# A change to a kernel

A Trainium2 kernel in raw Bass. Each change is traced through the code before it is run; then its result is given, and at the end why.

## The inputs

From the reference program:

~~~python
kernel_name = 'mk_metaformer_d4_conv_nhwc128_r4_5825f9'
~~~

The reference program's inputs, by name, type and shape:

~~~text
x: float32 [32, 16, 16, 32]
L0_conv_w_qkv: float32 [32, 384]
L0_conv_w_out: float32 [128, 32]
L0_conv_b_out: float32 [32]
L0_conv_ln_scale: float32 [32]
L0_ffn_sigma: float32 [16]
L0_ffn_phi: float32 [1024, 16]
L0_ffn_M_u: float32 [4, 3, 32, 32]
L0_ffn_M_phi_plus: float32 [4, 16, 32, 32]
L0_ffn_M_phi_minus: float32 [4, 16, 32, 32]
L0_ffn_log_weights: float32 [4]
L0_ffn_gumbel: float32 [4]
L1_conv_Wa1: float32 [32, 16]
L1_conv_ba1: float32 [16]
L1_conv_Wa2: float32 [32, 16]
L1_conv_ba2: float32 [16]
L1_conv_Wb1: float32 [32, 16]
L1_conv_bb1: float32 [16]
L1_conv_Wb2: float32 [32, 16]
L1_conv_bb2: float32 [16]
L1_conv_ln2_g: float32 [16]
L1_conv_ln2_b: float32 [16]
L1_conv_Wg: float32 [32, 32]
L1_conv_bg: float32 [32]
L1_conv_Wz: float32 [16, 32]
L1_conv_bz: float32 [32]
L1_ffn_W: float32 [32, 32]
L1_ffn_V: float32 [32, 32]
L1_ffn_gamma: float32 [32]
L1_ffn_beta: float32 [32]
L2_conv_W: float32 [9, 32, 32]
L2_ffn_gate_w: float32 [16, 32]
L2_ffn_gate_b: float32 [16]
L2_ffn_weight1: float32 [16, 33, 128]
L2_ffn_weight2: float32 [16, 129, 32]
L3_conv_W: float32 [9, 32, 32]
L3_ffn_W: float32 [32, 32]
L3_ffn_V: float32 [32, 32]
L3_ffn_gamma: float32 [32]
L3_ffn_beta: float32 [32]
~~~

## The kernel

This version passes the check below. Parts that the changes do not touch are left out, as marked.

~~~python
from contextlib import ExitStack
import concourse.bass as bass
from concourse import mybir
F32 = mybir.dt.float32
I32 = mybir.dt.int32
ALU = mybir.AluOpType
ACT = mybir.ActivationFunctionType
AX = mybir.AxisListType.X
P = 128
B, H, W, C = 32, 16, 16, 32
T = H * W
NQ = P // C
G = B // NQ
NT = T // NQ
CH = 4
CW_ = G * T // CH
QH = NT // CH
TC = T // CH
HEADS, DH = 4, 32
KF = 16
FRACS = 4
AR = 3
CT = 16
E, HID, TOPK = 16, 128, 8
TAPS = 9
LN_CONV, LN_TOK = 1e-6, 1e-5
BUSY = {2: 6, 3: 1, 4: 1, 5: 4, 6: 1, 7: 6, 8: 0}
BUSY_ROW = 1
WX_EARLY = [0, 2]
ROW_LN = 7
FILT_FROM = 3
ACT_BD = 3
SWEEPS = 11
SETTLED = 2.0 ** -20
CONSTS = [("centre", P), ("mean32", P), ("ones32", P), ("ident", P), ("quarter", P), ("ones", 1), ("par16", 8)]
W_ATTN = [("wv_t", P), ("wo_bd", P), ("wk", NQ * P), ("wq", NQ * P), ("bout", 1), ("lnsc", 1)]
W_STU = [("phi_cols", T), ("sigma", 1), ("lw", FRACS), ("gum", FRACS)]
W_LATE = [("wa", P), ("wb", P), ("wg", P), ("ab_bias", 4 * CT), ("bg", 1), ("wz", 8 * C), ("wz_rows", P), ("g2", 1),
          ("b2", 1), ("bz", 1),
          ("rwt0", P), ("rvt0", P), ("rgam0", 1), ("rbet0", 1), ("band0", 3 * P),
          ("rwt1", P), ("rvt1", P), ("rgam1", 1), ("rbet1", 1), ("band1", 3 * P),
          ("gwc", NQ * E), ("gb", 1), ("w2b", E)]
def width(parts):
    return sum(n for _, n in parts)
def build(nc, force_steps=False, **d):
    x, out = d["x"], d["out"]
    with ExitStack() as ctx:
        def sb(name, shape, dt=F32):
            return ctx.enter_context(nc.sbuf_tensor(name, shape, dt))
        def sem(name):
            return ctx.enter_context(nc.semaphore(name))
# ... lines 52 to 61 left out
        N_FILT, N_RAW, N_TOEP = (AR + T) * C, FRACS * C * C, (T + T // 2 + T // 4 + T // 8) * C
        arena = sb("arena", [P, N_FILT + N_RAW + N_TOEP])
        bank = ctx.enter_context(nc.psum_tensor("bank", [P, 8, CW_], F32))
        def pack(name, parts):
            tile = sb("sb_" + name, [P, width(parts)])
            at, cols = 0, {}
            for part, n in parts:
                cols[part] = tile[:, at:at + n]
                at += n
            return tile, cols
        consts, c_ = pack("consts", CONSTS)
        centre = c_["centre"]
        mean32 = c_["mean32"]
        ones32 = c_["ones32"]
        ident, ones, quarter = c_["ident"], c_["ones"], c_["quarter"]
        par16 = c_["par16"]
        w_attn, c_ = pack("w_attn", W_ATTN)
# ... lines 79 to 83 left out
        w_stu, c_ = pack("w_stu", W_STU)
        phi_cols = c_["phi_cols"]
        sigma, lw, gum = c_["sigma"], c_["lw"], c_["gum"]
        sig4 = sb("sig4", [P, 1])
        nsig4 = sb("nsig4", [P, 1])
        fw = sb("fw", [P, 8, FRACS])
        filt = arena[:, 0:N_FILT].rearrange("p (t e) -> p t e", e=C)
        SEG_T = [T, T // 2, T // 4, T // 8]
        SEG_AT = [0, T, T + T // 2, T + T // 2 + T // 4]
        toep = arena[:, N_FILT + N_RAW:].rearrange("p (t e) -> p t e", e=C)
        N_DIFF = (2 * QH - 1) * 4 * C
# ... lines 95 to 112 left out
        def S(name):
            if name not in s:
                s[name] = sem(name)
            return s[name]
        bankQ = bank[:, :, :].rearrange("p k (g t) -> p (k g) t", t=T)
        def chunkQ(a, j):
            return a[:, 2 * j:2 * j + 2, :]
        def tokens(a, j):
            return a[:, :, TC * j:TC * j + TC]
        def by_batch(a):
            return a.rearrange("p (g t) -> p g t", g=G)
        def flat(a, j):
            return a[:, j * CW_:(j + 1) * CW_]
        xQf = xQ[:, :, :].rearrange("p g t -> p (g t)")
        xRf = xR[:, :, :].rearrange("p t b -> p (t b)")
        LN_TRI = 3
        LN_RNN = 4
        def grid_cols(a, k):
            return a.rearrange("p (n j) -> p n j", j=W)[:, :, 4 * k:4 * k + 4]
        LN_EPS = [LN_CONV, LN_TOK, LN_TOK, LN_CONV, LN_TOK, LN_CONV, LN_TOK, LN_CONV, LN_TOK]
        def var_bank(i):
            return (4 if i // CH == LN_TRI else 6) + i % 2
        def ln_centre(pe, i, src):
            pe.matmul(bank[:, i % CH, :], centre, src, start=True, stop=True).then_inc(S("ln_centred"), 1)
        def ln_spread(pe, i):
            pe.wait_ge(S("ln_squared"), i + 1)
            if i >= 2:
                pe.wait_ge(S("ln_logged"), i - 1)
            pe.matmul(bank[:, var_bank(i), :], mean32, sq[:, i % 2, :], start=True, stop=True)\
                .then_inc(S("ln_var"), 1)
        def ln_pe(pe, k, src, ready):
            ready(0)
            ln_centre(pe, CH * k, src(0))
            for j in range(CH):
                if j + 1 < CH:
                    ready(j + 1)
                    ln_centre(pe, CH * k + j + 1, src(j + 1))
                ln_spread(pe, CH * k + j)
        def ln_square(act, i):
            act.wait_ge(S("ln_centred"), i + 1)
            if i >= 2:
                act.wait_ge(S("ln_var"), i - 1)
            act.activation(sq[:, i % 2, :], bank[:, i % CH, :], ACT.Square).then_inc(S("ln_squared"), 1)
        def ln_rstd(act, i):
            act.wait_ge(S("ln_var"), i + 1)
            if i >= 2:
                act.wait_ge(S("ln_rstd"), i - 1)
            act.activation(lnv[:, i % 2, :], bank[:, var_bank(i), :], ACT.Ln, bias=LN_EPS[i // CH])\
                .then_inc(S("ln_logged"), 1)
            act.wait_ge(S("ln_logged"), i + 1)
            if i >= 2:
                act.wait_ge(S("ln_applied"), i - 1)
            act.activation(rs[:, i % 2, :], lnv[:, i % 2, :], ACT.Exp, scale=-0.5).then_inc(S("ln_rstd"), 1)
        def ln_act(act, k):
            ln_square(act, CH * k)
            for j in range(CH):
                if j + 1 < CH:
                    ln_square(act, CH * k + j + 1)
                ln_rstd(act, CH * k + j)
        def ln_dve(dve, k, apply=None):
            for j in range(CH):
                i = CH * k + j
                dve.wait_ge(S("ln_rstd"), i + 1)
                if apply is None:
                    dve.tensor_tensor(flat(xn, j), bank[:, j, :], rs[:, i % 2, :], ALU.mult)\
                        .then_inc(S("ln_applied"), 1)
                else:
                    apply(j, i)
        at = [0, attn_scratch]
        def cut(n):
            at[0] += n
            assert at[0] <= (9216 if at[1] is attn_scratch else 24000)
            return at[1][:, at[0] - n:at[0]]
        def buf(n, k=2):
            return cut(n * k).rearrange("p (k n) -> p k n", k=k)
# ... lines 188 to 196 left out
        nkm = cut(32)
        kz = cut(32)
        rkz = cut(32)
        qm = cut(32).rearrange("p (k n) -> p k n", k=2)
        qz = cut(32).rearrange("p (k n) -> p k n", k=2)
        qrz = cut(32).rearrange("p (k n) -> p k n", k=2)
        yb = xR[:, :, :].rearrange("p t b -> p (t b)")
        U = CH * NQ
        XM_END = 12288
        at[:] = [0, arena]
        a_bd = cut(64 * 8 * 16).rearrange("p (m g i) -> p m g i", m=64, g=8)
        ab_pre = cut(2048)
        xm = cut(G * T)
        assert at[0] == XM_END
        xmQ = by_batch(xm)
        a_in = cut(1024)
        b_in = cut(1024)
        a_s = cut(1024)
        b_s = cut(1024)
        zc = cut(1024)
        gate = cut(2048)
        zq = ab_pre[:, 0:1024]
        zn = ab_pre[:, 1024:2048]
        zT = a_bd.rearrange("p m g i -> p (m g i)")[:, 0:1024]
        upd = a_bd.rearrange("p m g i -> p (m g i)")[:, 2048:4096]
        zst = cut(4 * 64).rearrange("p (k n) -> p k n", k=4)
        at[0] = 0
        yS = cut(G * (T + 1)).rearrange("p (g t) -> p g t", g=G)
        yF = cut(G * (T + 1)).rearrange("p (g t) -> p g t", g=G)
        zs = cut(G * T)
        pre = buf(CW_, CH)
        moved = cut(CH + 2)
        bst = cut(CH * 6).rearrange("p (k n) -> p k n", n=6)
        mv = cut(2)
        rst = cut(16)
        at[0] = XM_END
        carry = cut(H * 6 * B).rearrange("p (h w b) -> p h w b", h=H, w=6)
        at[0] = 0
        lg = cut(1024).rearrange("p (j t) -> p j t", j=4)
        ex = cut(1024).rearrange("p (j t) -> p j t", j=4)
        pm = cut(1024).rearrange("p (j t) -> p j t", j=4)
        rep = cut(1024).rearrange("p (j t) -> p j t", j=4)
# ... lines 239 to 244 left out
        moB = cut(4 * C).rearrange("p (j o) -> p j o", o=C)
        assert at[0] + 1024 <= XM_END - G * T
        moD = cut(4 * 256).rearrange("p (j m o) -> p j m o", j=4, m=8)
        ln_src = [lambda j: chunkQ(xQ, j), lambda j: flat(yb, j), lambda j: flat(xRf, j),
                  lambda j: tokens(xQ, j), lambda j: grid_cols(xQf, j), lambda j: flat(xRf, j),
                  lambda j: tokens(xQ, j), lambda j: flat(xRf, j), lambda j: tokens(xQ, j)]
        ACT_PHASES = [(0, 2)] * (CH - 1) + [(0,)]
        ACT_TO_R = [(q, 0) for q in range(NQ)] + [(0, 2), (2, 2)]
        def back(j, q, r):
            return (xQ[C * q:C * q + C, :, TC * j + r:TC * j + TC:NQ],
                    xR[C * r:C * r + C, NT // CH * j:NT // CH * (j + 1), q:B:NQ].rearrange("p t g -> p g t"))
        loads = []
        @block.sync
        def _(sp):
# ... lines 259 to 262 left out
            def load(name, dst, src):
                sp.dma_start(dst, src).then_inc(S(name), 16)
# ... lines 265 to 274 left out
            for n in range(FRACS):
                for r in range(NQ):
                    sp.dma_start(toep[C * r:C * r + C, SEG_AT[n]:SEG_AT[n] + SEG_T[n], :],
                                 filt[C * n:C * n + C, AR - r:AR - r + SEG_T[n], :]).then_inc(S("toep_in"), 16)
            sp.wait_ge(S("stu_ps"), CH)
            load("w_moe", w1[:, :, :], d["w1"].rearrange("e d h -> d e h"))
            load("w_moe", w2[:, :, :], d["w2"][:, 0:HID, :].rearrange("e h o -> h e o"))
# ... lines 282 to 287 left out
            sp.wait_ge(S("stored"), 16 * NQ)
        @block.gpsimd
        def _(pool):
            n = [0]
            def link(ins):
                n[0] += 1
                ins.then_inc(S("pool_step"), 1)
                pool.wait_ge(S("pool_step"), n[0])
            link(pool.memset(wvo[:, :, :], 0.0))
            pool.sem_inc(S("wvo_zero"), 1)
            link(pool.memset(filt[:, 0:AR, :], 0.0))
            pool.sem_inc(S("filt_zero"), 1)
            def q_normalise(u):
                pool.wait_ge(S("q_weight"), u + 1)
                if u >= 3:
                    pool.wait_ge(S("attn_ps"), u - 2)
                link(pool.tensor_tensor(qn[:, u % 3, :], qe[:, u % 2, :], qw[:, u % 2, :], ALU.mult))
                pool.sem_inc(S("q_norm"), 1)
            for u in range(U):
                q_normalise(u)
                if u < FRACS - 1:
                    pool.wait_ge(S("wm_scaled"), u + 2)
                    m = wm_raw[:, u + 1, :]
                    link(pool.tensor_tensor(m, m, wm_raw[:, u, :], ALU.add))
                if u == FRACS - 2:
                    pool.sem_inc(S("wm_seg"), 1)
                    pool.wait_ge(S("sig4"), 1)
                    link(pool.tensor_scalar(phi_cols[0:32, :], phi_cols[0:32, :], sig4[0:32, :], None, ALU.mult))
                    link(pool.tensor_scalar(phi_cols[32:64, 0:T:2], phi_cols[32:64, 0:T:2], sig4[32:64, :], None, ALU.mult))
                    link(pool.tensor_scalar(phi_cols[32:64, 1:T:2], phi_cols[32:64, 1:T:2], nsig4[32:64, :], None, ALU.mult))
                    pool.sem_inc(S("phi_cols"), 1)
            xr4 = xR[:, :, :].rearrange("p (h w) b -> p h w b", w=4)
            def add_rows(i):
                for j in range(CH):
                    pool.wait_ge(S("row_done"), H * i + 4 * j + 4)
                    rows = xr4[:, 4 * j:4 * j + 4]
                    link(pool.tensor_tensor(rows, rows, carry[:, 4 * j:4 * j + 4, 1:5, :], ALU.add))
                    pool.sem_inc(S("back_sum"), 1)
            def add_states(i):
                def add(j):
                    link(pool.tensor_tensor(chunkQ(xnQ, j), chunkQ(xQ, j), yF[:, 2 * j:2 * j + 2, 1:T + 1], ALU.add))
                if i == 1:
                    pool.wait_ge(S("back_v"), 2 * CH)
                    pool.wait_ge(S("back_a"), 2 * CH)
                for j in range(CH):
                    pool.wait_ge(S(f"sweep_y{i}"), CH * (SWEEPS - 1) + j + 1)
                    add(j)
                pool.wait_ge(S("verdict"), i + 1)
                by_steps = pool.value_load(unsettled[0:1, i:i + 1], min_val=0, max_val=1)
                with pool.If(by_steps != 0):
                    pool.wait_ge(S("y_final"), i + 1)
                    for j in range(CH):
                        pool.tensor_tensor(chunkQ(xnQ, j), chunkQ(xQ, j), yF[:, 2 * j:2 * j + 2, 1:T + 1], ALU.add)\
                            .then_inc(S(f"x_again{i}"), 1)
                        pool.wait_ge(S(f"x_again{i}"), j + 1)
                pool.sem_inc(S(f"x_rnn{i}"), 1)
            pool.wait_ge(S("x_tri"), CH)
            link(pool.memset(carry[:, :, 0, :], 0.0))
            link(pool.memset(carry[:, :, 5, :], 0.0))
            pool.sem_inc(S("edges"), 1)
            add_states(0)
            add_rows(0)
            add_rows(1)
            add_states(1)
        @block.tensor
        def _(pe):
            mm = pe.matmul
            def full(ps, lhsT, rhs):
                return mm(ps, lhsT, rhs, start=True, stop=True)
            def keep_busy(n, k, cols=CW_):
                for _ in range(n):
                    full(bank[:, k, 0:cols], ident, consts[:, 0:cols])
            pe.wait_ge(S("consts_in"), 16)
            ln_pe(pe, 0, ln_src[0], lambda j: pe.wait_ge(S("xq_in"), j + 1))
            def filters(m):
                if m == 0:
                    pe.wait_ge(S("phi_cols"), 1)
                    pe.wait_ge(S("wm_seg"), 1)
                else:
                    pe.wait_ge(S("filt_sb"), m)
                for e in (2 * m, 2 * m + 1):
                    last = full(bank[:, 1, (e % 2) * T:(e % 2 + 1) * T],
                                wm_raw.rearrange("p f (d e) -> p (f d) e", e=C)[:, :, e], phi_cols)
                last.then_inc(S("filt_ps"), 1)
            pe.wait_ge(S("w_attn_in"), 16)
            pe.wait_ge(S("ln_logged"), CH)
            full(bank[:, 6, 0:P], wv_t, wo_bd).then_inc(S("wvo_ps"), 1)
            def attn_proj(u):
                j, q = divmod(u, NQ)
                pe.wait_ge(S("ln_applied"), j + 1)
                if u == 0:
                    pe.wait_ge(S("ln_applied"), CH)
                    pe.wait_ge(S("wvo"), 1)
                if u >= 2:
                    pe.wait_ge(S("k_exp"), u - 1)
                full(bank[:, 5 * (u % 2), :], wk[:, q, :], flat(xn, j)).then_inc(S("k_ps"), 1)
                if u >= 1:
                    pe.wait_ge(S("q_shift"), u)
                full(bank[:, 2, :], wq[:, q, :], flat(xn, j)).then_inc(S("q_ps"), 1)
                if u >= 1:
                    pe.wait_ge(S("v_sb"), u)
                for i in range(4):
                    last = full(bank[:, 4, i * P:(i + 1) * P], xn[:, j * CW_ + i * P:j * CW_ + (i + 1) * P],
                                wvo[:, q, :])
                last.then_inc(S("v_ps"), 1)
            def attn_mid(u):
                pe.wait_ge(S("k_exp"), u + 1)
                if u >= 1:
                    pe.wait_ge(S("k_rows"), u)
                for i in range(4):
                    last = pe.transpose(bank[:, 3, i * P:(i + 1) * P], kE[:, u % 2, i * P:(i + 1) * P], ident)
                last.then_inc(S("k_tr"), 1)
            def attn_ctx(u):
                pe.wait_ge(S("k_rows"), u + 1)
                pe.wait_ge(S("v_sb"), u + 1)
                if u >= 1:
                    pe.wait_ge(S("ctx_sb"), u)
                for g in range(2):
                    for h in range(2):
                        i = 2 * g + h
                        last = mm(bank[:, 6, g * P:(g + 1) * P], kN[:, u % 2, i * P:(i + 1) * P],
                                  vo[:, u % 2, i * P:(i + 1) * P], start=(h == 0), stop=(h == 1))
                last.then_inc(S("ctx_ps"), 1)
            def attn_out(u):
                j, q = divmod(u, NQ)
                pe.wait_ge(S("ctx_sb"), u + 1)
                pe.wait_ge(S("q_norm"), u + 1)
                if j >= 1:
                    pe.wait_ge(S("attn_y"), j)
                for g in range(2):
                    last = full(bank[C * q:C * q + C, 7, g * T:(g + 1) * T], cwt[:, u % 3, g, :],
                                qn[:, u % 3, g * T:(g + 1) * T])
                last.then_inc(S("attn_ps"), 1)
            for i in range(U + 3):
                if i < U:
                    attn_proj(i)
                if 0 <= i - 1 < U:
                    attn_mid(i - 1)
                if i >= FILT_FROM:
                    filters(i - FILT_FROM)
                if 0 <= i - 2 < U:
                    attn_ctx(i - 2)
                if 0 <= i - 3 < U:
                    attn_out(i - 3)
            ln_pe(pe, 1, ln_src[1], lambda j: pe.wait_ge(S("attn_y"), CH))
            keep_busy(BUSY[2], 4)
            pe.wait_ge(S("xr_v"), 1)
            pe.wait_ge(S("xr_a"), 1)
            ln_pe(pe, 2, ln_src[2], lambda j: None)
            pe.wait_ge(S("toep_in"), 16 * FRACS * NQ)
            pe.wait_ge(S("ln_applied"), 3 * CH)
            def lag(seg, m):
                return toep[:, SEG_AT[seg] + 4 * m:SEG_AT[seg] + 4 * m + 4, :]
            def onto(k, lo, hi, lhs, cols, at, start=False, stop=False, **kw):
                return mm(bank[:, k, lo * B:hi * B], lhs, cols[:, at * B:(at + hi - lo) * B], start=start, stop=stop, **kw)
            for seg, lo, hi in ((3, 0, 8), (2, 8, 16), (1, 16, 32)):
                for m in range(hi):
                    t0 = max(lo, m)
                    last = onto(4 + lo // 16, t0 % 16, t0 % 16 + hi - t0, lag(seg, m), xn, t0 - m,
                                start=(m == 0 and seg != 2), stop=(m == hi - 1), skip_group_check=(seg >= 2))
                if hi % 16 == 0:
                    last.then_inc(S("stu_ps"), 1)
            pe.wait_ge(S("stu_halves"), 3)
            for n, m in enumerate([QH] + [m for m in range(1, 2 * QH) if m != QH]):
                lo, hi = max(0, m - QH), min(QH, m)
                last = onto(3, lo, hi, lag(0, m + QH), x01, lo + QH - m, start=(n == 0), stop=(n == 2 * QH - 2))
            last.then_inc(S("both_ps"), 1)
            for k, first, diff in ((6, 2 * QH, diff12), (7, 3 * QH, diff32)):
                for m in range(first - QH):
                    lo = max(0, m + 2 * QH - first)
                    onto(k, lo, QH, lag(0, m), xn, first + lo - m, start=(m == 0))
                    for j, bk, m_centre, m_spread in ((0, 6, 4, 8), (1, 7, 2, 6), (2, 7, 14, 18)):
                        if k == bk and m == m_centre:
                            pe.wait_ge(S("x_stu"), j + 1)
                            ln_centre(pe, CH * LN_TRI + j, tokens(xQ, j))
                        if k == bk and m == m_spread:
                            ln_spread(pe, CH * LN_TRI + j)
                for m in range(1, 2 * QH):
                    lo, hi = max(0, m - QH), min(QH, m)
                    onto(k, lo, hi, diff[:, 4 * (m - 1):4 * m, :], xn, (QH if k == 6 else 0) + lo + QH - m)
                pe.wait_ge(S("both_sb"), 1)
                mm(bank[:, k, :], ident, both, start=False, stop=True).then_inc(S("stu_ps"), 1)
            keep_busy(BUSY[3], 6)
            pe.wait_ge(S("x_stu"), CH)
            ln_centre(pe, CH * LN_TRI + CH - 1, tokens(xQ, CH - 1))
            ln_spread(pe, CH * LN_TRI + CH - 1)
            pe.wait_ge(S("w_late_in"), 16)
            pe.wait_ge(S("ln_applied"), 4 * CH)
            for k in range(2):
                for m in range(16):
                    cols = (xnH[:, m, :, :].rearrange("p g w -> p (g w)") if k == 0
                            else xmQ.rearrange("p g (h w) -> p (g h) w", w=W)[:, :, m])
                    last = full(bank[:, 4 * k + m // 4, (m % 4) * P:(m % 4 + 1) * P], cols, [wa, wb][k])
                last.then_inc(S("ab_ps"), 1)
            pe.wait_ge(S("a_pre"), 1)
            for j in range(CH):
                last = full(bank[:, j, :], wg, flat(xm, j))
            last.then_inc(S("gate_ps"), 1)
            pe.wait_ge(S("b_pre"), 1)
            pe.wait_ge(S("a_bd"), 2)
            pe.wait_ge(S("b_s"), 1)
            for m in range(64):
                last = full(bank[:, 4 + m // 32, (m % 32) * 16:(m % 32 + 1) * 16],
                            a_bd[:, m, :, :], b_s[:, m * 16:(m + 1) * 16])
            last.then_inc(S("z_ps"), 1)
            full(bank[:, 6, 0:1], wz_rows, b2).then_inc(S("bz_ps"), 1)
            pe.wait_ge(S("z_n"), 1)
            pe.wait_ge(S("bz2"), 1)
            for m in range(8):
                last = pe.transpose(bank[:, 6 + m // 4, (m % 4) * P:(m % 4 + 1) * P], zn[:, m * P:(m + 1) * P],
                                    ident)
            last.then_inc(S("z_tr"), 1)
            pe.wait_ge(S("z_t"), 1)
            pe.wait_ge(S("wz_g"), 1)
            pe.wait_ge(S("gate"), 1)
            for jj in range(16):
                for q in range(NQ):
                    last = full(bank[C * q:C * q + C, jj // 4, (jj % 4) * P:(jj % 4 + 1) * P], wz[:, jj % 8, :],
                                zT[:, (2 * q + jj // 8) * P:(2 * q + jj // 8 + 1) * P])
                if jj % 4 == 3:
                    last.then_inc(S("tri_ps"), 1)
            ln_pe(pe, LN_RNN, ln_src[LN_RNN], lambda k: pe.wait_ge(S("x_tri"), k + 1))
            def wx(i, k, j):
                pe.wait_ge(S("ln_applied"), CH * k + j + 1)
                full(bank[:, j, :], rwt[i], flat([xn, xm][i], j)).then_inc(S("wx_ps"), 1)
            def rnn(i, k):
                for j in range(WX_EARLY[i], CH):
                    wx(i, k, j)
                pe.wait_ge(S("bn_mean_in"), i + 1)
                full(bank[:, 4, 0:1], quarter, mv[:, 0:1]).then_inc(S("bn_mean"), 1)
                full(bank[:, 5, 1:2], rvt[i], rst[:, 12:13])
                pe.wait_ge(S("bn_var_in"), i + 1)
                full(bank[:, 5, 0:1], quarter, rst[:, 2:3]).then_inc(S("bn_var"), 1)
                for n in range(1, SWEEPS):
                    for j in range(CH):
                        if n == 1:
                            pe.wait_ge(S("bn_v"), i + 1)
                        pe.wait_ge(S(f"sweep_y{i}"), CH * (n - 1) + j + 1)
                        full(bank[:, 4 + j, :], rvt[i], yS[:, 2 * j:2 * j + 2, 0:T])\
                            .then_inc(S(f"sweep_ps{i}"), 1)
                pe.wait_ge(S("settled_rows"), i + 1)
                full(bank[0:1, 0, 0:1], moved[:, CH + 1:CH + 2], ones[:, 0:1]).then_inc(S("settled_sum"), 1)
                pe.wait_ge(S("verdict"), i + 1)
                by_steps = pe.value_load(unsettled[0:1, i:i + 1], min_val=0, max_val=1)
                zt = zs.rearrange("p (g t) -> p g t", g=G)
                with pe.If(by_steps != 0):
                    with pe.Fori(0, T // 2) as t2:
                        for k2 in range(2):
                            mm(bank[:, 6 + k2, 0:G], ident, zt[:, :, bass.ds(t2 * 2 + k2, 1)], start=True, stop=False)
                            pe.wait_ge(S(f"y_step{i}"), t2 * 2 + (k2 + 1))
                            mm(bank[:, 6 + k2, 0:G], rvt[i], yF[:, :, bass.ds(t2 * 2 + k2, 1)],
                               start=False, stop=True).then_inc(S(f"v_step{i}"), 1)
            def scan(i, k):
                keep_busy(BUSY[k], [5, 0][i])
                pe.wait_ge(S("xr_v"), 2 + i)
                pe.wait_ge(S("xr_a"), 2 + i)
                ln_pe(pe, k, ln_src[k], lambda j: None)
                def centre_next(j):
                    pe.wait_ge(S("back_v"), CH * i + j + 1)
                    pe.wait_ge(S("back_a"), CH * i + j + 1)
                    ln_centre(pe, CH * (k + 1) + j, tokens(xQ, j))
                for h in range(1, H):
                    pe.wait_ge(S("row_done"), H * i + h)
                    for w in range(3):
                        last = mm(bank[:, 4 + h % 2, 0:P], band[i][:, w, :], carry[:, h - 1, w:w + 4, :],
                                  start=(w == 0), stop=(w == 2))
                    last.then_inc(S("row_ps"), 1)
# ... lines 555 to 615 left out
        def _(act):
            n = [0]
            def link(ins):
                n[0] += 1
                ins.then_inc(S("act_step"), 1)
                act.wait_ge(S("act_step"), n[0])
            def lnexp():
                act.preload_act_table_set("natural_log_exp_and_others")
# ... lines 624 to 628 left out
            act.wait_ge(S("w_stu_in"), 16)
            link(act.activation(sig4[0:64, :], sigma[0:64, :], ACT.Ln))
            link(act.activation(sig4[0:64, :], sig4[0:64, :], ACT.Exp, scale=0.25))
            act.activation(nsig4[32:64, :], sig4[32:64, :], ACT.Copy, scale=-1.0).then_inc(S("sig4"), 1)
            act.wait_ge(S("wvo_ps"), 1)
            act.wait_ge(S("wvo_zero"), 1)
            for q in range(NQ):
                rows = slice(C * q, C * q + C)
                last = act.activation(wvo[rows, q, :], bank[rows, 6, 0:P], ACT.Copy, scale=DH ** -0.5 / T)
            last.then_inc(S("wvo"), 1)
            def a_k(u):
                act.wait_ge(S("k_max"), u + 1)
                if u >= 2:
                    act.wait_ge(S("k_tr"), u - 1)
                for g in range(2):
                    last = act.activation(kE[:, u % 2, g * T:(g + 1) * T], bank[:, 5 * (u % 2), g * T:(g + 1) * T], ACT.Exp,
                                          bias=nkm[:, 2 * u + g:2 * u + g + 1],
                                          accum_out=kz[:, 2 * u + g:2 * u + g + 1])
                last.then_inc(S("k_exp"), 1)
            def a_v(u):
                act.wait_ge(S("v_ps"), u + 1)
                if u >= 2:
                    act.wait_ge(S("ctx_ps"), u - 1)
                act.activation(vo[:, u % 2, :], bank[:, 4, :], ACT.Copy).then_inc(S("v_sb"), 1)
            def a_q(u):
                act.wait_ge(S("q_shift"), u + 1)
                if u >= 2:
                    act.wait_ge(S("q_norm"), u - 1)
                act.activation(qe[:, u % 2, :], qs[:, u % 2, :], ACT.Exp).then_inc(S("q_exp"), 1)
            def a_kn(u):
                act.wait_ge(S("k_tr"), u + 1)
                if u >= 2:
                    act.wait_ge(S("ctx_ps"), u - 1)
                act.activation(kN[:, u % 2, :], bank[:, 3, :], ACT.Copy).then_inc(S("k_rows"), 1)
            def a_y(j):
                act.wait_ge(S("attn_ps"), NQ * (j + 1))
                act.activation(flat(yb, j), bank[:, 7, :], ACT.Identity, bias=bout).then_inc(S("attn_y"), 1)
            def a_filters(m):
                act.wait_ge(S("filt_ps"), m + 1)
                act.activation(filt[:, AR:, 2 * m:2 * m + 2].rearrange("p t e -> p e t"),
                               bank[:, 1, :].rearrange("p (e t) -> p e t", e=2), ACT.Copy).then_inc(S("filt_sb"), 1)
            for i in range(U + 3):
                if i == 1:
                    act.wait_ge(S("w_spec_in"), 32)
                    act.wait_ge(S("fw_done"), 1)
                    for n_ in range(FRACS):
                        act.activation(wm_raw[:, n_, :], wm_raw[:, n_, :], ACT.Copy, scale=fw[:, 7, n_:n_ + 1])\
                            .then_inc(S("wm_scaled"), 1)
                if i < U:
                    a_k(i)
                if 0 <= i - 1 < U:
                    a_kn(i - 1)
                if i < U:
                    a_v(i)
                    a_q(i)
                if i >= FILT_FROM:
                    a_filters(i - FILT_FROM)
                if i >= 3 and (i - 3) % NQ == NQ - 1:
                    a_y((i - 3) // NQ)
            ln_act(act, 1)
            def to_layout_r(k, dep, v):
                act.wait_ge(S(dep), v)
                for q in range(NQ):
                    for r in range(NQ):
                        if (q, r) in ACT_TO_R:
                            last = act.activation(
                                xR[C * r:C * r + C, :, q:B:NQ].rearrange("p t g -> p g t"),
                                (by_batch(xn) if dep == "x_rnn0" else xQ)[C * q:C * q + C, :, r:T:NQ], ACT.Copy)
                last.then_inc(S("xr_a"), 1)
            to_layout_r(0, "x_attn", CH)
            ln_act(act, 2)
            act.wait_ge(S("both_ps"), 1)
            act.activation(both, bank[:, 3, :], ACT.Copy).then_inc(S("both_sb"), 1)
            for i in range(CH * LN_TRI, CH * LN_TRI + CH):
                ln_square(act, i)
                ln_rstd(act, i)
            def sigmoids():
                act.preload_act_table_set("sigmoid_and_others")
            sigmoids()
            act.wait_ge(S("a_in"), 1)
            act.activation(a_s[:, :], a_in[:, :].rearrange("p (h m) -> p m h", h=16), ACT.Sigmoid).then_inc(S("a_s"), 1)
            act.wait_ge(S("b_in"), 1)
            act.activation(b_s[:, :], b_in[:, :].rearrange("p (h m) -> p m h", h=16), ACT.Sigmoid).then_inc(S("b_s"), 1)
            act.wait_ge(S("a_s"), 1)
            for g in range(ACT_BD):
                last = act.activation(a_bd[:, :, g, :], a_s.rearrange("p (m i) -> p m i", i=16), ACT.Copy,
                                      scale=par16[:, g:g + 1])
            last.then_inc(S("a_bd"), 1)
            act.wait_ge(S("gate_ps"), 1)
            act.activation(gate[:, :], bank[:, 0:4, :], ACT.Sigmoid, bias=bg).then_inc(S("gate"), 1)
            lnexp()
            act.wait_ge(S("z_c"), 1)
            act.activation(zq[:, :], zc[:, :], ACT.Square).then_inc(S("z_sq"), 1)
            act.wait_ge(S("z_var"), 1)
            link(act.activation(zst[:, 2, :], zst[:, 1, :], ACT.Ln, bias=LN_TOK, scale=1.0 / CT))
            act.activation(zst[:, 3, :], zst[:, 2, :], ACT.Exp, scale=-0.5).then_inc(S("z_rstd"), 1)
            act.wait_ge(S("z_tr"), 1)
            act.activation(zT[:, :], bank[:, 6:8, :], ACT.Copy).then_inc(S("z_t"), 1)
            ln_act(act, LN_RNN)
            def rnn(i, k):
                act.wait_ge(S("bn_v"), i + 1)
                link(act.activation(rst[:, 5:6], rst[:, 10:11], ACT.Ln, bias=LN_TOK))
                act.activation(rst[:, 6:7], rst[:, 5:6], ACT.Exp, scale=-0.5).then_inc(S("bn_rstd"), 1)
                sigmoids()
                for j in range(CH):
                    act.wait_ge(S("z_in"), CH * i + j + 1)
                    act.activation(yS[:, 2 * j:2 * j + 2, 1:T + 1], flat(zs, j).rearrange("p (g t) -> p g t", g=2),
                                   ACT.Sigmoid, bias=rst[:, 11:12]).then_inc(S(f"sweep_y{i}"), 1)
                for n in range(1, SWEEPS):
                    y = yF if n == SWEEPS - 1 else yS
                    for j in range(CH):
                        act.wait_ge(S(f"sweep_pre{i}"), CH * (n - 1) + j + 1)
                        act.activation(y[:, 2 * j:2 * j + 2, 1:T + 1], pre[:, j, :].rearrange("p (g t) -> p g t", g=2),
                                       ACT.Sigmoid).then_inc(S(f"sweep_y{i}"), 1)
                act.wait_ge(S("verdict"), i + 1)
                by_steps = act.value_load(unsettled[0:1, i:i + 1], min_val=0, max_val=1)
                with act.If(by_steps != 0):
                    act.sem_inc(S(f"y_step{i}"), 1)
                    with act.Fori(0, T // 2) as t2:
                        for k2 in range(2):
                            act.wait_ge(S(f"v_step{i}"), t2 * 2 + (k2 + 1))
                            act.activation(yF[:, :, bass.ds(t2 * 2 + (k2 + 1), 1)], bank[:, 6 + k2, 0:G],
                                           ACT.Sigmoid).then_inc(S(f"y_step{i}"), 1)
                    act.wait_ge(S(f"y_step{i}"), T + 1)
                act.sem_inc(S("y_final"), 1)
            def scan_back(i, k):
                for j in range(CH):
                    act.wait_ge(S("back_sum"), CH * i + j + 1)
                    for q in range(NQ):
                        for r in ACT_PHASES[j]:
                            last = act.activation(*back(j, q, r), ACT.Copy)
                    last.then_inc(S("back_a"), 1)
                    if j == CH - 1:
                        ln_rstd(act, CH * (k + 1) + j - 1)
                    ln_square(act, CH * (k + 1) + j)
                    if j != CH - 2:
                        ln_rstd(act, CH * (k + 1) + j)
# ... lines 766 to 774 left out
            act.wait_ge(S("xtok_ps"), 1)
            act.activation(xtok.rearrange("p g h n -> p (g h n)"), bank[:, 0:4, :].rearrange("p k n -> p (k n)"), ACT.Copy).then_inc(S("xtok"), 1)
            act.preload_act_table_set("gelu_and_others")
            act.wait_ge(S("hid_ps"), 1)
# ... lines 779 to 785 left out
        def _(dve):
            n = [0]
            def link(ins):
                n[0] += 1
                ins.then_inc(S("dve_step"), 1)
                dve.wait_ge(S("dve_step"), n[0])
# ... lines 792 to 798 left out
            link(dve.tensor_tensor(fw[:, 0, :], lw, gum, ALU.add))
            dve.tensor_reduce(out=fw[:, 2, 0:1], in_=fw[:, 0, :], axis=AX, op=ALU.max, negate=True).then_inc(S("fw_z"), 1)
            dve.wait_ge(S("fw_exp"), 1)
            link(dve.reciprocal(fw[:, 2, 2:3], fw[:, 2, 1:2]))
            link(dve.tensor_scalar(fw[:, 3, :], fw[:, 1, :], fw[:, 2, 2:3], None, ALU.mult))
            link(dve.tensor_reduce(out=fw[:, 2, 3:4], in_=fw[:, 3, :], axis=AX, op=ALU.max))
            link(dve.tensor_scalar(fw[:, 4, :], fw[:, 3, :], fw[:, 2, 3:4], None, ALU.is_equal))
            link(dve.memset(fw[:, 5, :], 0.0))
            for f in range(1, FRACS):
                link(dve.tensor_tensor(fw[:, 5, f:f + 1], fw[:, 5, f - 1:f], fw[:, 4, f - 1:f], ALU.max))
            link(dve.tensor_tensor(fw[:, 4, :], fw[:, 4, :], fw[:, 5, :], ALU.is_gt))
            link(dve.tensor_tensor(fw[:, 6, :], fw[:, 4, :], fw[:, 3, :], ALU.subtract))
            dve.tensor_tensor(fw[:, 7, :], fw[:, 6, :], fw[:, 3, :], ALU.add).then_inc(S("fw_done"), 1)
            def v_k(u):
                dve.wait_ge(S("k_ps"), u + 1)
                dve.tensor_reduce(out=nkm[:, 2 * u:2 * u + 2],
                                  in_=bank[:, 5 * (u % 2), :].rearrange("p (g t) -> p g t", g=2),
                                  axis=AX, op=ALU.max, negate=True).then_inc(S("k_max"), 1)
            def v_q(u):
                dve.wait_ge(S("q_ps"), u + 1)
                link(dve.tensor_reduce(out=qm[:, u % 2, :], in_=bank[:, 2, :].rearrange("p (k r) -> p k r", r=32),
                                       axis=AX, op=ALU.max, negate=True, apply_transpose=True))
                link(dve.transpose(qb[:, u % 2, :].rearrange("p (k r) -> p k r", r=32),
                                   qm[:, u % 2, :].rearrange("p (k o) -> p k o", o=1).to_broadcast([P, 16, 32])))
                if u >= 2:
                    dve.wait_ge(S("q_exp"), u - 1)
                dve.tensor_tensor(qs[:, u % 2, :], bank[:, 2, :], qb[:, u % 2, :], ALU.add).then_inc(S("q_shift"), 1)
            def v_qw(u):
                dve.wait_ge(S("q_exp"), u + 1)
                link(dve.tensor_reduce(out=qz[:, u % 2, :], in_=qe[:, u % 2, :].rearrange("p (k r) -> p k r", r=32),
                                       axis=AX, op=ALU.add, apply_transpose=True))
                link(dve.reciprocal(qrz[:, u % 2, :], qz[:, u % 2, :]))
                if u >= 2:
                    dve.wait_ge(S("q_norm"), u - 1)
                dve.transpose(qw[:, u % 2, :].rearrange("p (k r) -> p k r", r=32),
                              qrz[:, u % 2, :].rearrange("p (k o) -> p k o", o=1).to_broadcast([P, 16, 32]))\
                    .then_inc(S("q_weight"), 1)
            def v_ctx(u):
                link(dve.reciprocal(rkz[:, 2 * u:2 * u + 2], kz[:, 2 * u:2 * u + 2]))
                dve.wait_ge(S("ctx_ps"), u + 1)
                if u >= 3:
                    dve.wait_ge(S("attn_ps"), u - 2)
                rz = rkz[:, 2 * u:2 * u + 2].rearrange("p (g o) -> p g o", o=1).to_broadcast([P, 2, C])
                heads = bank[:, 6, 0:2 * P].rearrange("p (g h c) -> p g h c", g=2, h=HEADS)
                for h in range(HEADS):
                    rows = slice(C * h, C * h + C)
                    last = dve.tensor_tensor(cwt[rows, u % 3, :, :], heads[rows, :, h, :], rz[rows], ALU.mult)
                last.then_inc(S("ctx_sb"), 1)
# ... lines 847 to 854 left out
            def attn_apply(j, i):
                dve.tensor_tensor(flat(xn, j), bank[:, j, :], rs[:, i % 2, :], ALU.mult).then_inc(S("ln_applied"), 1)
                dve.wait_ge(S("ln_applied"), i + 1)
                dve.scalar_tensor_tensor(out=flat(xQf, j), in0=flat(xn, j), scalar=lnsc,
                                         in1=flat(xQf, j), op0=ALU.mult, op1=ALU.add).then_inc(S("x_attn"), 1)
            ln_dve(dve, 1, attn_apply)
            def to_layout_r(dep, v):
                dve.wait_ge(S(dep), v)
                for q in range(NQ):
                    for r in range(NQ):
                        if (q, r) not in ACT_TO_R:
                            last = dve.tensor_copy(
                                xR[C * r:C * r + C, :, q:B:NQ].rearrange("p t g -> p g t"),
                                (by_batch(xn) if dep == "x_rnn0" else xQ)[C * q:C * q + C, :, r:T:NQ])
                last.then_inc(S("xr_v"), 1)
# ... lines 870 to 877 left out
            def add_stu(j):
                dve.wait_ge(S("stu_ps"), j + 1)
                stu = bank[:, 4 + j, :].rearrange("p (t b) -> p t b", b=B)
                for q in range(NQ):
                    for r in range(NQ):
                        xs, _ = back(j, q, r)
                        last = dve.tensor_tensor(xs, stu[C * r:C * r + C, :, q:B:NQ].rearrange("p t g -> p g t"), xs,
                                                 ALU.add)
                last.then_inc(S("x_stu"), 1)
            def twice(j, i):
                h4 = xnH[:, 4 * j:4 * j + 4, :, :].rearrange("p h g w -> p g h w")
                for out_ in (tokens(xmQ, j).rearrange("p g (h w) -> p g h w", w=W), h4):
                    last = dve.tensor_tensor(out_, bank[:, j, :].rearrange("p (g h w) -> p g h w", g=G, w=W),
                                             rs[:, i % 2, :].rearrange("p (g h w) -> p g h w", g=G, w=W), ALU.mult)
                last.then_inc(S("ln_applied"), 1)
            def normalise(j):
                dve.wait_ge(S("ln_rstd"), CH * LN_TRI + j + 1)
                twice(j, CH * LN_TRI + j)
# ... lines 896 to 904 left out
            for k in range(2):
# ... lines 906 to 913 left out
                dve.tensor_tensor((b_in if k else a_in).rearrange("p (m c) -> p m c", c=CT), pre4[:, :, 0:CT], pre4[:, :, CT:2 * CT],
                                  ALU.mult).then_inc(S(["a_in", "b_in"][k]), 1)
            dve.wait_ge(S("a_s"), 1)
            for g in range(ACT_BD, 8):
                last = dve.tensor_scalar(a_bd[:, :, g, :], a_s.rearrange("p (m i) -> p m i", i=16),
                                         par16[:, g:g + 1], None, ALU.mult)
            last.then_inc(S("a_bd"), 1)
            dve.wait_ge(S("z_ps"), 1)
            zp = bank[:, 4:6, :].rearrange("p k n -> p (k n)").rearrange("p (q c j) -> p q j c", q=NQ, c=CT)
# ... lines 923 to 928 left out
            dve.tensor_tensor(bz2[:, :], bank[:, 6, 0:1], bz, ALU.add).then_inc(S("bz2"), 1)
            dve.tensor_scalar(wz[:, :, :], wz[:, :, :], g2, None, ALU.mult).then_inc(S("wz_g"), 1)
            dve.wait_ge(S("z_sq"), 1)
            dve.tensor_reduce(out=zst[:, 1, :], in_=z4[1], axis=AX, op=ALU.add).then_inc(S("z_var"), 1)
# ... lines 933 to 935 left out
            dve.tensor_tensor(zn.rearrange("p (m c) -> p m c", c=CT), zc.rearrange("p (m c) -> p m c", c=CT), zr,
                              ALU.mult).then_inc(S("z_n"), 1)
            dve.wait_ge(S("gate"), 1)
            dve.wait_ge(S("bz2"), 1)
            def add_triangle(k):
                dve.wait_ge(S("tri_ps"), k + 1)
                up, ga, xc = (grid_cols(a, k) for a in (upd, gate, xQf))
                link(dve.scalar_tensor_tensor(out=up, in0=bank[:, k, :].rearrange("p (j n) -> p n j", j=4),
                                              scalar=bz2[:, :], in1=ga, op0=ALU.add, op1=ALU.mult))
                dve.tensor_tensor(xc, xc, up, ALU.add).then_inc(S("x_tri"), 1)
            def normalise_cols(k):
                n = CH * LN_RNN + k
                dve.wait_ge(S("ln_rstd"), n + 1)
                dve.tensor_tensor(flat(xn, k), bank[:, k, :], rs[:, n % 2, :], ALU.mult).then_inc(S("ln_applied"), 1)
            for k in range(4):
                add_triangle(k)
# ... lines 952 to 1001 left out
            def scan(i, k):
# ... lines 1003 to 1007 left out
                def back_half(j, qs):
                    dve.wait_ge(S("back_sum"), CH * i + j + 1)
                    for q in qs:
                        for r in range(NQ):
                            if r not in ACT_PHASES[j]:
                                last = dve.tensor_copy(*back(j, q, r))
                    if qs[-1] == NQ - 1:
                        last.then_inc(S("back_v"), 1)
                def normalise(j):
                    n = CH * (k + 1) + j
                    dve.wait_ge(S("ln_rstd"), n + 1)
                    dve.tensor_tensor([tokens(xmQ, j), by_batch(flat(xm, j))][i], by_batch(bank[:, j, :]),
                                      by_batch(rs[:, n % 2, :]), ALU.mult)\
                        .then_inc(S("ln_applied"), 1)
                for h in range(1, H):
                    dve.wait_ge(S("row_ps"), (H - 1) * i + h)
                    dve.scalar_tensor_tensor(out=carry[:, h, 1:5, :],
                                             in0=bank[:, 4 + h % 2, 0:P].rearrange("p (w b) -> p w b", b=B), scalar=0.0,
                                             in1=xn[:, h * P:(h + 1) * P].rearrange("p (w b) -> p w b", b=B),
                                             op0=ALU.max, op1=ALU.add).then_inc(S("row_done"), 1)
                    if h in (5, 9, 13):
                        back_half(h // 4 - 1, (0, 1))
# ... lines 1030 to 1085 left out
def lay_out(x, **w):
# ... lines 1087 to 1089 left out
    def blocks(m, n=NQ):
        r, c = m.shape
        out = np.zeros((n * r, n * c), f)
        for q in range(n):
            out[q * r:(q + 1) * r, q * c:(q + 1) * c] = m
        return out
    def by_block(m):
        out = np.zeros((NQ, C, NQ, m.shape[-1]), f)
        for q in range(NQ):
            out[q, :, q] = m[q] if m.ndim == 3 else m
        return out.reshape(P, -1)
    def rows(v, n=P):
        return np.tile(v.reshape(1, -1), (n, 1))
    def column(v):
        return np.tile(v.reshape(-1, 1), (P // v.size, 1))
    def padded(m):
        return np.concatenate([m, np.zeros((P - m.shape[0], m.shape[1]), f)])
    def gather(parts, table):
        for name, n in parts:
            assert table[name].shape == (P, n), (name, table[name].shape)
        return np.ascontiguousarray(np.concatenate([table[n] for n, _ in parts], axis=1))
    eye = np.eye(P, dtype=f)
    mean = blocks(np.full((C, C), 1.0 / C, f))
    consts = {"centre": blocks(np.eye(C, dtype=f) - f(1.0 / C)), "mean32": mean, "ones32": blocks(np.ones((C, C), f)), "ident": eye,
              "quarter": np.tile(np.eye(C, dtype=f) / NQ, (NQ, NQ)), "ones": np.ones((P, 1), f),
              "par16": np.kron(np.eye(8, dtype=f), np.ones((16, 1), f))}
    qkv = w["L0_conv_w_qkv"]
    attn = {"wv_t": np.tile(qkv[:, 2 * P:].T, (1, NQ)),
# ... lines 1118 to 1131 left out
    late = {"wa": blocks(np.concatenate([t["Wa1"], t["Wa2"]], axis=1)),
            "wb": blocks(np.concatenate([t["Wb1"], t["Wb2"]], axis=1)), "wg": blocks(t["Wg"]),
            "ab_bias": rows(np.concatenate([t["ba1"], t["ba2"], t["bb1"], t["bb2"]])), "bg": column(t["bg"]),
            "wz": blocks(t["Wz"], 8), "wz_rows": padded(np.tile(t["Wz"], (1, NQ))), "g2": column(t["ln2_g"]),
# ... lines 1136 to 1152 left out
def kernel(**inputs):
# ... lines 1154 to 1159 left out
    for name, a in lay_out(**inputs).items():
        arrays[f"in_{name}"] = _np.ascontiguousarray(a)
        args[name] = nc.dram_tensor(f"in_{name}", a.shape, _mybir.dt.from_np(a.dtype), kind="ExternalInput").ap()
    args["out"] = nc.dram_tensor("out_0", (B, H, W, C), _mybir.dt.float32, kind="ExternalOutput").ap()
# ... lines 1164 to 1167 left out
~~~

## The check

Each version is built for the chip and then run in the instruction-level simulator with its race detector on. The run must end, and the outputs must be finite and agree with the reference within bounds. A version can fail by a data race, a semaphore race, a deadlock, NaN or inf, wrong values, a read of memory that it has not written, or a refusal by the build. The simulator fills memory that was never written with NaN and refuses most reads of bytes that still belong to an earlier tile. The race detector takes semaphore waits and drains, with what follows from them, as order. Queue order serves between TensorE's matmuls and transposes, except in the row-tile case below; on another engine it does not order a compute instruction's write after an earlier compute instruction's read, whatever the distance. It also counts as data races, when nothing orders them, two engines on one PSUM bank and 32-partition quadrant, reads included; two matmuls from different row tiles of one tiling mode into one bank and quadrant; and two Pool instructions in which different Q7 cores both read or both write the same 16 partitions, the cores being counted from each operand's start partition. A wait on an engine's compute instruction covers its earlier compute instructions. Most reads of SBUF or PSUM bytes last written under another tensor's name are refused, padding included.

## Change 1, to the kernel above

~~~diff
--- before.py
+++ after.py
@@ -28,7 +28,7 @@
 BUSY_ROW = 1
 WX_EARLY = [0, 2]
 ROW_LN = 7
-FILT_FROM = 3
+FILT_FROM = 2
 ACT_BD = 3
 SWEEPS = 11
 SETTLED = 2.0 ** -20
@@ -303,6 +303,11 @@
                     pool.wait_ge(S("attn_ps"), u - 2)
                 link(pool.tensor_tensor(qn[:, u % 3, :], qe[:, u % 2, :], qw[:, u % 2, :], ALU.mult))
                 pool.sem_inc(S("q_norm"), 1)
+            pool.wait_ge(S("sig4"), 1)
+            link(pool.tensor_scalar(phi_cols[0:32, :], phi_cols[0:32, :], sig4[0:32, :], None, ALU.mult))
+            link(pool.tensor_scalar(phi_cols[32:64, 0:T:2], phi_cols[32:64, 0:T:2], sig4[32:64, :], None, ALU.mult))
+            link(pool.tensor_scalar(phi_cols[32:64, 1:T:2], phi_cols[32:64, 1:T:2], nsig4[32:64, :], None, ALU.mult))
+            pool.sem_inc(S("phi_cols"), 1)
             for u in range(U):
                 q_normalise(u)
                 if u < FRACS - 1:
@@ -311,11 +316,6 @@
                     link(pool.tensor_tensor(m, m, wm_raw[:, u, :], ALU.add))
                 if u == FRACS - 2:
                     pool.sem_inc(S("wm_seg"), 1)
-                    pool.wait_ge(S("sig4"), 1)
-                    link(pool.tensor_scalar(phi_cols[0:32, :], phi_cols[0:32, :], sig4[0:32, :], None, ALU.mult))
-                    link(pool.tensor_scalar(phi_cols[32:64, 0:T:2], phi_cols[32:64, 0:T:2], sig4[32:64, :], None, ALU.mult))
-                    link(pool.tensor_scalar(phi_cols[32:64, 1:T:2], phi_cols[32:64, 1:T:2], nsig4[32:64, :], None, ALU.mult))
-                    pool.sem_inc(S("phi_cols"), 1)
             xr4 = xR[:, :, :].rearrange("p (h w) b -> p h w b", w=4)
             def add_rows(i):
                 for j in range(CH):
@@ -418,12 +418,12 @@
                     last = full(bank[C * q:C * q + C, 7, g * T:(g + 1) * T], cwt[:, u % 3, g, :],
                                 qn[:, u % 3, g * T:(g + 1) * T])
                 last.then_inc(S("attn_ps"), 1)
-            for i in range(U + 3):
+            for i in range(max(U + 3, FILT_FROM + C // 2)):
                 if i < U:
                     attn_proj(i)
                 if 0 <= i - 1 < U:
                     attn_mid(i - 1)
-                if i >= FILT_FROM:
+                if FILT_FROM <= i < FILT_FROM + C // 2:
                     filters(i - FILT_FROM)
                 if 0 <= i - 2 < U:
                     attn_ctx(i - 2)
@@ -667,7 +667,7 @@
                 act.wait_ge(S("filt_ps"), m + 1)
                 act.activation(filt[:, AR:, 2 * m:2 * m + 2].rearrange("p t e -> p e t"),
                                bank[:, 1, :].rearrange("p (e t) -> p e t", e=2), ACT.Copy).then_inc(S("filt_sb"), 1)
-            for i in range(U + 3):
+            for i in range(max(U + 3, FILT_FROM + C // 2)):
                 if i == 1:
                     act.wait_ge(S("w_spec_in"), 32)
                     act.wait_ge(S("fw_done"), 1)
@@ -681,9 +681,9 @@
                 if i < U:
                     a_v(i)
                     a_q(i)
-                if i >= FILT_FROM:
+                if FILT_FROM <= i < FILT_FROM + C // 2:
                     a_filters(i - FILT_FROM)
-                if i >= 3 and (i - 3) % NQ == NQ - 1:
+                if 3 <= i < U + 3 and (i - 3) % NQ == NQ - 1:
                     a_y((i - 3) // NQ)
             ln_act(act, 1)
             def to_layout_r(k, dep, v):
~~~

### Trace

1. The hunks, in order.
   - Hunk 1: `FILT_FROM` goes from 3 to 2. It shifts `filters` (PSUM bank 1, `filt_ps`) and `a_filters` (bank 1 into `filt`, `filt_sb`).
   - Hunks 2 and 3: on Pool, the wait on `sig4`, the three `phi_cols` scalings and the `phi_cols` increment move from inside trip u = 2 to before the loop over u. `wm_seg` stays at u = 2.
   - Hunk 4: the TensorE loop becomes `range(max(U + 3, FILT_FROM + C // 2))`, and `filters` gets an upper bound.
   - Hunk 5: the ScalarE loop gets the same range.
   - Hunk 6: `a_filters` gets the same bound, and `a_y` is limited to i < U + 3.

2. Loop ranges. U = CH * NQ = 16 and C // 2 = 16, so the range is max(19, 18) = 19, as before. `filters(m)` runs at i = 2..17 with m = 0..15. Before, it ran at i = 3..18 with the same m. `filt_ps` and `filt_sb` still reach 16. `a_y` runs at i = 6, 10, 14 and 18 for j = 0..3, all below 19, so its bound changes nothing. No filter column is lost or written twice.

3. Does the early Pool block read unready bytes? It opens with `pool.wait_ge(S("sig4"), 1)`. ScalarE increments `sig4` on the `nsig4` activation, after `act.wait_ge(S("w_stu_in"), 16)` and two linked activations that fill `sig4[0:64]`. The loaded pack that holds `phi_cols`, and both scale columns, are therefore ready. The three scalings are each followed by a wait on `pool_step`, so `sem_inc(S("phi_cols"), 1)` comes after completed writes. They touch partitions 0 to 63 only, as before.

4. Can the early Pool wait block ScalarE? On ScalarE the `sig4` instructions precede the `wvo_ps` and `wvo_zero` waits and the whole attention loop. Pool issues its increments of `wvo_zero` and `filt_zero` before the moved block. None of the printed ScalarE lines from the `w_stu_in` wait up to the `sig4` increment waits for `q_norm` or another later Pool result. Lines 624 to 628 are left out, but nothing printed ties them to a later Pool result. The move itself closes.

5. Bank 1 at the new time. `filters(0)` writes bank 1. The first layer norm also used bank 1 for `ln_centre` i = 1, read by the apply that increments `ln_applied`. `attn_proj(0)` has `pe.wait_ge(S("ln_applied"), CH)`, which is 4, so all those reads are finished before i = 2. Bank 1 is in none of the attention helpers: they use 0 and 5, 2, 4, 3, 6 and 7. This closes.

6. Which event does `filters(0)` need now? It waits on `phi_cols` >= 1 and `wm_seg` >= 1. TensorE at i = 2 issues in this order: `attn_proj(2)`, `attn_mid(1)`, `filters(0)`, `attn_ctx(0)`. `attn_out` starts at i = 3. Can `wm_seg` arrive before `attn_ctx(0)` is issued?

7. Pool side. `wm_seg` is incremented at `if u == FRACS - 2`, u = 2, after `q_normalise(u)` in the same trip. `q_normalise(2)` waits `q_weight` >= 3, and its `attn_ps` wait applies only for u >= 3. The `wm_scaled` >= 4 wait is met by ScalarE's four scalings at i = 1. So `wm_seg` needs the third `q_weight`.

8. VectorE side. The third `q_weight` comes from `v_qw(2)`, which begins `dve.wait_ge(S("q_exp"), u + 1)`, that is `q_exp` >= 3. The order of the VectorE loop lies in left-out lines 847 to 854, but this wait is inside the printed function and holds in any order.

9. ScalarE side. The third `q_exp` comes from `a_q(2)` in trip i = 2. Trip 2 runs `a_k(2)`, `a_kn(1)`, `a_v(2)`, `a_q(2)`.
   - `a_k(2)` needs `k_max` >= 3 and `k_tr` >= 1. `attn_proj(2)` feeds `k_ps`, and `attn_mid(0)` at i = 1 gave the first `k_tr`.
   - `a_kn(1)` needs `k_tr` >= 2, given by `attn_mid(1)`, which precedes `filters(0)`.
   - `a_v(2)` needs `v_ps` >= 3, given by `attn_proj(2)`. It then has `if u >= 2: act.wait_ge(S("ctx_ps"), u - 1)`, which is `ctx_ps` >= 1.

10. Who raises `ctx_ps` to 1? Only `last.then_inc(S("ctx_ps"), 1)` in `attn_ctx`, first for u = 0. On TensorE `attn_ctx(0)` is placed at i = 2, after `filters(0)`. The waits of `filters(0)` hold TensorE's stream, so `attn_ctx(0)` is not reached. The Trainium skill allows the engine to pull only weight loads ahead of in-flight matmuls; matmuls keep program order, so the increment of `ctx_ps` cannot overtake.

11. The ring closes. TensorE `filters(0)` waits for `wm_seg`. Pool's `wm_seg` waits for `q_weight` 3, VectorE's `v_qw(2)` waits for `q_exp` 3, and ScalarE's `a_q(2)` sits behind `a_v(2)`, which waits for `ctx_ps` 1. That increment belongs to `attn_ctx(0)`, behind `filters(0)`. No schedule or timing avoids this.

12. Was the ring open before? With `FILT_FROM = 3`, `filters(0)` sat in trip 3. `attn_ctx(0)` had been issued at the end of trip 2, needing only `k_rows` 1 and `v_sb` 1, both available from ScalarE trips 0 and 1. `ctx_ps` reached 1, `a_v(2)` and `a_q(2)` ran, and `wm_seg` followed. The shift by one trip closes the ring. Moving the `phi_cols` work forward does not help, because `wm_seg` still follows `q_normalise(2)`.

13. Remaining places. ScalarE's `a_filters(0)` at i = 2 comes after `a_q(2)`, so it adds no earlier wait. For m >= 1, `filters(m)` waits `filt_sb` >= m from ScalarE trip m + 1, one TensorE trip earlier; those increments are never reached.

14. Weighing. Ranges, bank 1 and the moved Pool block are all sound. The one fault is the four-engine cycle, certain on every schedule and met at the third TensorE trip, before any output exists. The forecast is a deadlock.

Verdict before the run: it deadlocks (chance of passing: 2 in 100).

### Result

The version deadlocked.

~~~text
DeadlockException: Deadlock detected!
simulate(): machine quiescent with 22 timeline(s) still parked — deadlock:
  core 0 I-120: parked on SemWait { wait: SyncWait { sync_type: semaphore, id: 117, ant_name: Some("q_weight"), wait_mode: sem_ge_imm, wait_value: Some(3), wait_reg: None }, receive_overhead_ns: 35 }
  core 0 I-2010: parked on SemWait { wait: SyncWait { sync_type: semaphore, id: 153, ant_name: Some("ctx_ps"), wait_mode: sem_ge_imm, wait_value: Some(1), wait_reg: None }, receive_overhead_ns: 8 }
  core 0 I-2999: parked on SemWait { wait: SyncWait { sync_type: semaphore, id: 153, ant_name: Some("ctx_ps"), wait_mode: sem_ge_imm, wait_value: Some(1), wait_reg: None }, receive_overhead_ns: 7 }
[cut]
~~~

## Trying a fix

Step 11 already found this ring. The message's I-120 waits for `q_weight` 3, the wait of `q_normalise(2)` before `wm_seg`; its waits for `ctx_ps` 1 match the blocked increment of `attn_ctx(0)`. The message is cut. A repair must give `wm_seg` without `q_normalise(2)`.

~~~diff
--- before.py
+++ after.py
@@ -311,9 +311,9 @@
             for u in range(U):
                 q_normalise(u)
-                if u < FRACS - 1:
-                    pool.wait_ge(S("wm_scaled"), u + 2)
-                    m = wm_raw[:, u + 1, :]
-                    link(pool.tensor_tensor(m, m, wm_raw[:, u, :], ALU.add))
-                if u == FRACS - 2:
+                if u == 0:
+                    for s_ in range(FRACS - 1):
+                        pool.wait_ge(S("wm_scaled"), s_ + 2)
+                        m = wm_raw[:, s_ + 1, :]
+                        link(pool.tensor_tensor(m, m, wm_raw[:, s_, :], ALU.add))
                     pool.sem_inc(S("wm_seg"), 1)
             xr4 = xR[:, :, :].rearrange("p (h w) b -> p h w b", w=4)
~~~

`wm_seg` now follows only `q_normalise(0)` and the four scalings at the head of ScalarE trip 1, none of which needs `ctx_ps`. `filters(0)` can pass and `attn_ctx(0)` follows. The three adds keep their order, waits and links, and `wm_seg` still rises once. `filters(1)` needs ScalarE trip 2, which needs only `ctx_ps` 1. The left-out VectorE loop order is the main risk, a small one, since the first `q_weight` likely needs no work past TensorE trip 1. Chance of passing: 90 in 100.

The patched version passed the check.

The pass confirms that the patch cures the ring with `FILT_FROM = 2` kept; the patched version was not run on a chip. The cause says "A repair must give `wm_seg` without `q_normalise(2)`". That is too strong: issuing `filters(0)` in trip 3, as with `FILT_FROM = 3`, would also open the printed ring. The forecast guessed at the left-out VectorE order. Its words "which needs only `ctx_ps` 1" hold for the count of `ctx_ps` alone: the printed ScalarE trip 2 also waits for `k_max` 3, `k_tr` 2, `v_ps` 3, `q_shift` 3, `q_norm` 1 and `filt_ps` 1. The patch gives up the spread of the adds: `q_normalise(1)` now waits behind all four scalings.

## Why change 1 failed

The deciding rule comes from the code's waits, together with in-order matmuls from the Trainium skill's TensorE page: only weight loads are pulled ahead, so an increment issued behind a blocked wait cannot arrive. Before the change, the end of trip 2 protected these lines, because `attn_ctx(0)` was issued there, one trip ahead of `filters(0)`. A chip would hang too (not run), since these waits cannot be satisfied.

The trace in hindsight. The forecast of a deadlock was right. Step 10 decided it and step 11 closed the ring; both hold. Step 8 met the left-out VectorE loop and rested only on the wait inside `v_qw`. Two instructions in the printed part of the message were parked on `ctx_ps`: one is likely ScalarE's `a_v(2)` and the other VectorE's `v_ctx(0)`, a second wait for the same missing increment that the trace did not mention. Whether `v_qw(2)` also stood behind `v_ctx(0)` depends on the left-out VectorE loop; the ring does not need it. Step 4 touched left-out lines 624 to 628. The Pool wait on the third `q_weight` shows that Pool got past the moved block, so `sig4` did arrive. Step 12 saw that `wm_seg` still followed `q_normalise(2)`; the patched version passed once that tie was cut.

To carry over. When a constant moves one stage a trip earlier in hand-interleaved engine streams, follow each of its waits through the other engines, and check that no needed increment is issued behind the stage's waits on its own in-order engine, whether in the same trip or a later one. Moving only one of the stage's prerequisites earlier can leave another to close the ring.
